# A change to a kernel

A Trainium2 kernel in raw Bass. Each change is traced through the code before it is run; then its result is given, and at the end why.

## The inputs

From the reference program:

~~~python
kernel_name = 'mk_flamingo_gated_d2_seqx_r4_31cad4'
~~~

The reference program's inputs, by name, type and shape:

~~~text
x: float32 [4, 512, 512]
ctx_512: float32 [4, 512, 128]
g_xattn: float32 [2]
g_ffn: float32 [2]
L0_xattn_W_k: float32 [128, 128]
L0_xattn_b_k: float32 [128]
L0_xattn_ln_gamma: float32 [512]
L0_xattn_ln_beta: float32 [512]
L0_ffn_gate_kernel: float32 [512, 32]
L0_ffn_gate_proj: float32 [32, 512, 192]
L0_ffn_up_proj: float32 [32, 512, 192]
L0_ffn_down_proj: float32 [32, 192, 512]
L1_xattn_Wq: float32 [2048, 512]
L1_xattn_w_kc_q: float32 [16, 128, 384]
L1_xattn_w_kc_kv: float32 [16, 128, 128]
L1_xattn_W_qr: float32 [16, 384, 64]
L1_xattn_W_kr: float32 [16, 128, 64]
L1_xattn_Wo: float32 [512, 2048]
L1_ffn_input_ids: int32 [4, 256]
L1_ffn_gate_w: float32 [16, 512]
L1_ffn_gate_b: float32 [16]
L1_ffn_W1: float32 [16, 352, 512]
L1_ffn_W3: float32 [16, 352, 512]
L1_ffn_W2: float32 [16, 512, 352]
L1_ffn_Ws1: float32 [352, 512]
L1_ffn_Ws3: float32 [352, 512]
L1_ffn_Ws2: float32 [512, 352]
~~~

## The kernel

This version passes the check below. Parts that the changes do not touch are left out, as marked.

~~~python
from contextlib import ExitStack
import concourse.bass as bass
from concourse import mybir
F32 = mybir.dt.float32
F32R = mybir.dt.float32r
I32 = mybir.dt.int32
U32 = mybir.dt.uint32
ALU = mybir.AluOpType
ACT = mybir.ActivationFunctionType
AX_X = mybir.AxisListType.X
ds = bass.ds
P = 128
B = 4
S = 512
T = B * S
D = 512
DC = D // P
NT = T // P
SJ = S // P
# ... lines 20 to 24 left out
TILE = 256
SUB = TILE // P
passed = []
def until(eng, sem, value):
    eng.wait_ge(sem, value)
    if not isinstance(value, int):
        eng.sem_inc(passed[0], 1)
class Steps:
    def __init__(self, eng, sem, base=0):
        self.eng, self.sem, self.base, self.n = eng, sem, base, 0
# ... lines 35 to 37 left out
    def settle(self):
        until(self.eng, self.sem, self.base + self.n)
# ... lines 40 to 46 left out
    def sem(name):
        made.append(nc.alloc_semaphore(name=prefix + name))
        return made[-1]
# ... lines 50 to 54 left out
def constants(nc, mem, sem, g_in):
# ... lines 56 to 58 left out
    before = mem("before", [P, P])
    mhalf = mem("mhalf", [P, NT])
# ... lines 61 to 65 left out
    with nc.Block() as block:
# ... lines 67 to 79 left out
        def _(dve):
            dve.memset(ones[:], 1.0).then_inc(ready, 1)
            dve.memset(mhalf[:], -0.5).then_inc(ready, 1)
# ... lines 83 to 92 left out
def first_layer_attention(nc, cst, X, x_in, ctxT_in, wkT_in, bk_in, gamma_in, beta_in, gk_in, xn_dram, tab_dram,
                          running, to_clear, K=8, E=32):
    with ExitStack() as ctx:
        def mem(name, shape, dt=F32):
            return ctx.enter_context(nc.sbuf_tensor("a_" + name, shape, dt))
        def bank(name):
            return ctx.enter_context(nc.psum_tensor("a_" + name, [P, 512], F32))
        sem = semaphores(nc, ctx, "a_")
        M = SJ * K
        wkT, brow, bcol = mem("wkT", [P, C]), mem("brow", [P, C]), mem("bcol", [P, 1])
        gamma, beta = mem("gamma", [P, S]), mem("beta", [P, S])
# ... lines 104 to 108 left out
        sim = mem("sim", [P, SJ, S])
        stats, mv = mem("stats", [P, SJ, 6]), mem("mv", [P, SJ, 2])
        ve, rstd, nbias = mem("ve", [P, SJ]), mem("rstd", [P, SJ]), mem("nbias", [P, SJ])
# ... lines 112 to 133 left out
        var_r, rstd_r, nb_r = sem("var_ready"), sem("rstd_ready"), sem("nbias_ready")
        n_r, tr_r, trs_r = sem("rows_normal"), sem("transposed"), sem("transposes_kept")
        kvp_r, kv_r, kvTp_r, kvT_r = sem("kv_made"), sem("kv_kept"), sem("kvT_made"), sem("kvT_kept")
        outp_r, outT_r, simp_r = sem("out_made"), sem("out_kept"), sem("sim_made")
        sn_r, sg_r, top_r, e_r = sem("sim_normal"), sem("sim_scaled"), sem("top_ready"), sem("exp_ready")
# ... lines 139 to 141 left out
        rows_out, tab_init, tab_out, iota_r = sem("rows_out"), sem("tab_init"), cst["a_table_out"], sem("iota")
# ... lines 143 to 148 left out
        with nc.Block() as block:
            @block.sync
            def _(sp):
# ... lines 152 to 155 left out
                sp.dma_start(gamma[:], gamma_in.partition_broadcast(P)).then_inc(consts_in, 16)
# ... lines 157 to 161 left out
                sp.dma_start(tab_dram[0:E * T, :].rearrange("(p c) w -> p (c w)", p=P),
                             init[:].rearrange("p c w -> p (c w)")).then_inc(tab_init, 16)
                sp.wait_ge(zeros_r, 1)
                sp.dma_start(xn_dram[T:T + P, :], zeros[:]).then_inc(tab_init, 16)
                with sp.Fori(0, B) as b:
                    until(sp, kvTp_r, b)
                    until(sp, kvp_r, b)
                    sp.dma_start(ctxT[:], ctxT_in[ds(b, 1)].rearrange("a d l -> (a d) l")).then_inc(ctx_in, 16)
                    for rows in to_clear:
                        for j in range(SJ):
                            sp.dma_start(rows[0:T, :].rearrange("(n p) d -> n p d", p=P)[ds(SJ * b + j, 1)].rearrange(
                                "a p d -> (a p) d"), zeros[:]).then_inc(cleared, 16)
                    until(sp, n_r, 8 * b + 8)
                    sp.dma_start(xnv[ds(b, 1)].rearrange("a p j d -> (a p) j d"), N[:]).then_inc(rows_out, 16)
                for rows in to_clear:
                    sp.dma_start(rows[T:T + P, :], zeros[:]).then_inc(cleared, 16)
                sp.wait_ge(rows_out, 16 * B)
                sp.wait_ge(tab_init, 32)
                sp.wait_ge(cleared, 16 * (NT + 1) * len(to_clear))
            @block.scalar
            def _(act):
                act.wait_ge(consts_in, 96)
                with act.Fori(0, B) as b:
                    def normalise(half):
                        until(act, nb_r, 3 * b + (1 if half == 0 else 3))
                        if half == 0:
                            until(act, rows_out, 16 * b)
                            until(act, tr_r, 8 * b)
                        else:
                            until(act, tr_r, 8 * b + 4)
                        for j in range(SJ):
                            act.activation(N[:, j, :], X[:, ds(SJ * b + j, 1), :].rearrange("p a d -> p (a d)"),
                                           ACT.Identity, bias=nbias[:, j:j + 1],
                                           scale=rstd[:, j:j + 1]).then_inc(n_r, 1)
                    def keep_transposes(half):
                        if half == 1:
# ... lines 198 to 200 left out
                        for c in (1, 3):
                            until(act, tr_r, 8 * b + 4 * half + c + 1)
                            act.activation(NT_[:, c, :], tr[1][:, :], ACT.Copy).then_inc(trs_r, 1)
# ... lines 204 to 208 left out
                    act.activation(outT[:], outp[:], ACT.Copy).then_inc(outT_r, 1)
                    until(act, nb_r, 3 * b + 2)
                    until(act, x_r, 4 * b)
                    for j in range(SJ):
                        act.activation(sim[:, j, :], simp[j][:], ACT.Identity, bias=nbias[:, j:j + 1],
                                       scale=rstd[:, j:j + 1]).then_inc(sn_r, 1)
                    for j in range(SJ):
                        until(act, top_r, 4 * b + j + 1)
                        act.activation(sim[:, j, :], sim[:, j, :], ACT.Exp, bias=top[:, j:j + 1],
# ... lines 218 to 221 left out
                    act.activation(w8[:], w8[:], ACT.Exp).then_inc(w8_r, 1)
            @block.gpsimd
            def _(pool):
                pool.iota(iota_e[:], [[1, E]], base=0, channel_multiplier=0).then_inc(iota_r, 1)
                pool.iota(e16[:], [[0, SJ], [T // P, E]], base=0, channel_multiplier=0).then_inc(iota_r, 1)
                pool.iota(ids[:], [[P, SJ], [0, K]], base=0, channel_multiplier=1).then_inc(iota_r, 1)
                pool.iota(init[:, :, 0], [[0, P * 4]], base=T, channel_multiplier=1).then_inc(init_r, 1)
                pool.memset(init[:, :, 1], 0).then_inc(init_r, 1)
                with pool.Fori(0, B) as b:
                    def power(n):
                        until(pool, var_r, 3 * b + n)
                        pool.tensor_tensor(rstd[:], ve[:], cst["mhalf"][:, 0:SJ], ALU.pow).then_inc(rstd_r, 1)
                    power(1)
                    power(2)
                    for j in range(SJ):
                        until(pool, sn_r, 4 * b + j + 1)
                        pool.tensor_tensor(sim[:, j, :], sim[:, j, :], gamma[:], ALU.mult).then_inc(sg_r, 1)
                    power(3)
                    pool.wait_ge(tab_init, 32)
                    until(pool, route_r, b + 1)
                    pool.wait_ge(tab_init, 32)
                    for m in range(M):
                        j, k = divmod(m, K)
                        pool.indirect_dma_start(
                            out=tab_dram, out_offset=bass.IndirectOffsetOnAxis(ap=slot[:, m:m + 1], axis=0),
                            in_=entry[:, j, k, :], in_offset=None).then_inc(tab_out, 16)
                pool.wait_ge(tab_out, 16 * M * B)
            @block.tensor
            def _(pe):
                pe.wait_ge(consts_in, 96)
                with pe.Fori(0, B) as b:
                    def transposes(half):
                        until(pe, n_r, 8 * b + 4 * half + 4)
                        for c in range(DC):
                            if c >= 2:
                                until(pe, trs_r if c % 2 else dve_tr, 4 * b + 2 * half + 1)
                            elif half == 1 or c == 1:
# ... lines 259 to 261 left out
                            mm.then_inc(tr_r, 1)
# ... lines 263 to 281 left out
                    until(pe, sn_r, 4 * b)
# ... lines 283 to 299 left out
            def _(dve):
# ... lines 301 to 307 left out
                with dve.Fori(0, B) as b:
                    step = Steps(dve, dve_s, b * DVE_A)
                    def moments(half, src):
# ... lines 311 to 323 left out
                        dve.engine_nop().then_inc(var_r, 1)
# ... lines 325 to 328 left out
                        dve.scalar_tensor_tensor(nbias[:], mv[:, :, 0], -1.0, rstd[:], ALU.mult,
                                                 ALU.mult).then_inc(nb_r, 1)
# ... lines 331 to 347 left out
                    for j in range(SJ):
# ... lines 349 to 352 left out
                        dve.tensor_scalar(top[:, j:j + 1], top[:, j:j + 1], -1.0, None, ALU.mult).then_inc(top_r, 1)
# ... lines 354 to 373 left out
                    dve.tensor_tensor(w8[:], logit8[:], logit8[:, :, 0:1].to_broadcast([P, SJ, 8]),
                                      ALU.subtract).then_inc(d8_r, 1)
# ... lines 376 to 383 left out
                    for j in range(SJ):
                        nxt = pref[:, j + 1, :] if j + 1 < SJ else running[:]
# ... lines 386 to 419 left out
def plan_tiles(nc, cst, running, bounds, cols, plan_dram, tab_dram, table, E=32):
    with ExitStack() as ctx:
        def mem(name, shape, dt=F32):
            return ctx.enter_context(nc.sbuf_tensor("p_" + name, shape, dt))
        sem = semaphores(nc, ctx, "p_")
# ... lines 425 to 429 left out
        expert, first, col = mem("expert", [P, 1]), mem("first", [P, 1]), mem("col", [P, 1])
# ... lines 431 to 434 left out
        with nc.Block() as block:
# ... lines 436 to 442 left out
            def _(dve):
# ... lines 444 to 454 left out
                step(dve.tensor_tensor_scan(upto[:, 1:E + 1], cst["ones"][:, 0:E], ntile[:], 0.0, ALU.mult, ALU.add))
# ... lines 456 to 463 left out
                step(dve.tensor_reduce(expert[:], past[:], AX_X, ALU.add))
                step(dve.tensor_tensor(pastn[:], past[:], ntile[:], ALU.mult))
                step.settle()
                step(dve.tensor_reduce(first[:], pastn[:], AX_X, ALU.add))
                step.settle()
                step(dve.tensor_tensor(first[:], tile_f[:], first[:], ALU.subtract))
                step(dve.tensor_scalar(expert[:], expert[:], float(T // P), None, ALU.mult))
                step.settle()
                step(dve.scalar_tensor_tensor(col[:], first[:], float(SUB), expert[:], ALU.mult, ALU.add))
                step.settle()
                step(dve.tensor_scalar(col_i[:], col[:], float(E * T // P - SUB), None, ALU.min))
# ... lines 475 to 485 left out
def experts(nc, cst, name, xn_dram, accs, table, gu_in, dn_in, chunks, pieces, bounds, cols, n_tiles, pairs, tail):
    with ExitStack() as ctx:
        def mem(nm, shape, dt=F32):
            return ctx.enter_context(nc.sbuf_tensor(name + nm, shape, dt))
        def bank(nm, dt=F32):
# ... lines 491 to 497 stand in the diff
        dn_lo = [mem(f"dn_lo{i}", [P, NQ, D], F32R) for i in (0, 1)]
        x = mem("x", [P, SUB, D], F32R)
        x_hi, x_lo = mem("x_hi", [P, DC, TILE], F32R), mem("x_lo", [P, DC, TILE], F32R)
        sg, h = mem("sg", [P, NQ, TILE]), mem("h", [P, NQ, TILE])
        h_hi, h_lo = mem("h_hi", [P, NQ, TILE], F32R), mem("h_lo", [P, NQ, TILE], F32R)
        y, warm = mem("y", [P, SUB, D]), mem("warm", [1, 1])
        gidx, sidx, sw = mem("gidx", [P, SUB], I32), mem("sidx", [P, SUB], I32), mem("sw", [P, SUB])
# ... lines 505 to 511 stand in the diff
        dn_r, y_r = sem("down_made"), sem("y_ready")
        sidx_r, added = sem("sidx"), [cst[f"{name}rows_added{s}"] for s in range(SUB)]
        dve_s = sem("dve")
        dynamic = not isinstance(bounds, list)
        def span(eng, e):
            if not dynamic:
                return (bounds[e], bounds[e + 1]) if isinstance(e, int) else (e, e + 1)
            return (eng.value_load(bounds[0:1, ds(e, 1)], min_val=0, max_val=n_tiles - 1),
                    eng.value_load(bounds[0:1, ds(e + 1, 1)], min_val=1, max_val=n_tiles))
        def each_expert(eng, body):
            with eng.Fori(0, pairs) as i:
                body(2 * i, 0, False)
                body(2 * i + 1, 1, False)
            for e in tail:
# ... lines 526 to 549 stand in the diff
                def column(g):
                    if dynamic:
                        return pool.value_load(cols[0:1, ds(g, 1)], min_val=0, max_val=table.shape[1] - SUB)
                    return g * SUB
                def gather(g, c):
                    pool.tensor_copy(gidx[:], table[:, ds(c, SUB), 0]).then_inc(gidx_r, 1)
                    until(pool, gidx_r, g + 1)
                    for s in range(SUB):
                        pool.indirect_dma_start(
                            out=x[:, s, :].bitcast(F32), out_offset=None, in_=xn_dram,
                            in_offset=bass.IndirectOffsetOnAxis(ap=gidx[:, s:s + 1], axis=0)).then_inc(x_in, 16)
                gather(0, column(0))
                pool.wait_ge(tr_r, 1)
# ... lines 563 to 576 stand in the diff
                        pool.indirect_dma_start(
                            out=accs[s], out_offset=bass.IndirectOffsetOnAxis(ap=sidx[:, s:s + 1], axis=0),
                            in_=y[:, s, :], in_offset=None, compute_op=ALU.add).then_inc(added[s], 16)
                until(pool, x_in, 16 * SUB * (end + 2))
                for s in range(SUB):
# ... lines 582 to 632 stand in the diff
                        dve.tensor_tensor(h[0:rows, q, :], gup[chunks[uc][2]][up:up + rows, 0:TILE],
                                          sg[up:up + rows, q, :], ALU.mult).then_inc(h_r, 1)
                        until(dve, h_r, NQ * g + q + 1)
                        dve.tensor_copy(h_hi[0:rows, q, :], h[0:rows, q, :]).then_inc(dve_s, 1)
# ... lines 637 to 648 stand in the diff
            def _(pe):
                def transposes(g):
                    until(pe, x_in, 16 * SUB * (g + 1))
                    until(pe, xlo_r, 2 * g)
                    for c in range(DC):
                        for s in range(SUB):
# ... lines 655 to 661 stand in the diff
                        if bk in owner:
                            until(pe, h_r, NQ * g + owner[bk] + 1)
                        owner[bk] = piece_of[n]
                        for c in range(DC):
                            w_hi, w_lo = gu_hi[parity][:, c, at:at + cols_n], gu_lo[parity][:, c, at:at + cols_n]
                            out = gup[bk][0:cols_n, 0:TILE]
                            pe.matmul(out, w_hi, x_hi[:, c, :], start=(c == 0), stop=False)
                            pe.matmul(out, w_hi, x_lo[:, c, :], start=False, stop=False)
                            mm = pe.matmul(out, w_lo, x_hi[:, c, :], start=False, stop=(c == DC - 1))
# ... lines 671 to 676 stand in the diff
                            a_hi = h_hi[0:rows, q, s * P:(s + 1) * P]
                            a_lo = h_lo[0:rows, q, s * P:(s + 1) * P]
                            w_hi, w_lo = dn_hi[parity][0:rows, q, :], dn_lo[parity][0:rows, q, :]
                            pe.matmul(dnp[s][:], a_hi, w_hi, start=(q == 0), stop=False)
                            pe.matmul(dnp[s][:], a_hi, w_lo, start=False, stop=False)
                            mm = pe.matmul(dnp[s][:], a_lo, w_hi, start=False, stop=(q == NQ - 1))
                            if q == NQ - 1:
                                mm.then_inc(dn_r, 1)
                piece_of = {}
# ... lines 686 to 693 stand in the diff
PIECES_A = [(64, 0, 0, 0, 64), (128, 1, 0, 2, 0)]
CHUNKS_B = [(0, 128, 0), (128, 128, 1), (256, 128, 2), (384, 128, 3), (512, 96, 0), (608, 96, 1)]
PIECES_B = [(128, 0, 0, 1, 0), (128, 2, 0, 3, 0), (96, 4, 0, 5, 0)]
H = 16
R = 64
# ... lines 699 to 701 left out
WR = P + D
def add_and_transpose(nc, cst, X, accs, ctx_in, cos_k, sin_k, xT_hi, xT_lo, kv, kvT_hi, kvT_lo):
    with ExitStack() as ctx:
        def mem(name, shape, dt=F32):
            return ctx.enter_context(nc.sbuf_tensor("t_" + name, shape, dt))
        sem = semaphores(nc, ctx, "t_")
        acc, N = mem("acc", [P, SUB, SJ, D]), mem("N", [P, SJ, D])
        stats, mv = mem("stats", [P, SJ, 6]), mem("mv", [P, SJ, 2])
        ve, rstd, nbias = mem("ve", [P, SJ]), mem("rstd", [P, SJ]), mem("nbias", [P, SJ])
# ... lines 711 to 714 left out
        tabs_in, acc_in, ctx_s, x_r, var_r, rstd_r, nb_r, n_r, tr_r, kv_r, kvp_r, hi_r, lo_r, khi_r, klo_r, dve_s = (
            sem(n) for n in ("tabs_in", "acc_in", "ctx_in", "x_added", "var", "rstd", "nbias", "rows_normal",
# ... lines 717 to 720 left out
        with nc.Block() as block:
            @block.sync
            def _(sp):
                sp.dma_start(cos[:], cos_k).then_inc(tabs_in, 16)
                sp.dma_start(sin[:], sin_k).then_inc(tabs_in, 16)
                with sp.Fori(0, B) as b:
                    until(sp, x_r, b)
                    for s in range(SUB):
                        sp.dma_start(acc[:, s, :, :],
                                     av[s][ds(b, 1)].rearrange("a p j d -> (a p) j d")).then_inc(acc_in, 16)
                    until(sp, kv_r, b)
                    sp.dma_start(c_in[:], cv[ds(b, 1)].rearrange("a p j c -> (a p) j c")).then_inc(ctx_s, 16)
            @block.gpsimd
            def _(pool):
                with pool.Fori(0, B) as b:
                    until(pool, var_r, b + 1)
                    pool.tensor_tensor(rstd[:], ve[:], cst["mhalf"][:, 0:SJ], ALU.pow).then_inc(rstd_r, 1)
            @block.scalar
            def _(act):
                with act.Fori(0, B) as b:
                    until(act, nb_r, b + 1)
                    until(act, tr_r, DC * b)
                    for j in range(SJ):
                        act.activation(N[:, j, :], X[:, ds(SJ * b + j, 1), :].rearrange("p a d -> p (a d)"),
                                       ACT.Identity, bias=nbias[:, j:j + 1], scale=rstd[:, j:j + 1]).then_inc(n_r, 1)
                    until(act, kvp_r, b + 1)
                    act.activation(kvT_hi[:, ds(S * b, S)], kvp[:], ACT.Copy).then_inc(khi_r, 1)
                    for c in range(DC):
                        until(act, tr_r, DC * b + c + 1)
                        act.activation(xT_hi[:, c, ds(S * b, S)], trp[c][:], ACT.Copy).then_inc(hi_r, 1)
            @block.tensor
            def _(pe):
                with pe.Fori(0, B) as b:
# ... lines 754 to 760 left out
                    for c in range(DC):
                        for j in range(SJ):
                            mm = pe.transpose(trp[c][:, j * P:(j + 1) * P], N[:, j, c * P:(c + 1) * P], cst["ident"][:])
                        mm.then_inc(tr_r, 1)
            @block.vector
            def _(dve):
                dve.wait_ge(tabs_in, 32)
                with dve.Fori(0, B) as b:
# ... lines 769 to 773 left out
                    dve.scalar_tensor_tensor(xs, acc[:, 0, :, :], cst["tanhg"][:, 2:3], xs, ALU.mult, ALU.add).then_inc(x_r, 1)
# ... lines 775 to 781 left out
                    dve.tensor_scalar(ve[:], mv[:, :, 1], LN_EPS, None, ALU.add).then_inc(var_r, 1)
# ... lines 783 to 790 left out
                    dve.tensor_copy(kv[:, ds(SJ * b, SJ), :], t1[:]).then_inc(kv_r, 1)
                    until(dve, rstd_r, b + 1)
                    dve.scalar_tensor_tensor(nbias[:], mv[:, :, 0], -1.0, rstd[:], ALU.mult, ALU.mult).then_inc(nb_r, 1)
                    until(dve, khi_r, b + 1)
                    dve.tensor_tensor(kvT_lo[:, ds(S * b, S)], kvp[:], kvT_hi[:, ds(S * b, S)].bitcast(F32),
                                      ALU.subtract).then_inc(klo_r, 1)
                    for c in range(DC):
                        until(dve, hi_r, DC * b + c + 1)
                        dve.tensor_tensor(xT_lo[:, c, ds(S * b, S)], trp[c][:], xT_hi[:, c, ds(S * b, S)].bitcast(F32),
                                          ALU.subtract).then_inc(lo_r, 1)
                    assert step.n == STEPS
def second_layer_attention(nc, cst, X, ws_in, wqr_in, wr_in, cosT_in, sinT_in, xT_hi, xT_lo, kv, kvT_hi, kvT_lo):
    with ExitStack() as ctx:
        def mem(name, shape, dt=F32):
            return ctx.enter_context(nc.sbuf_tensor("s_" + name, shape, dt))
        sem = semaphores(nc, ctx, "s_")
# ... lines 807 to 840 left out
        def nxt(b, parity):
            return (b + 1, parity) if b + 1 < B else (0, 1 - parity)
        with nc.Block() as block:
            @block.sync
            def _(sp):
                sp.dma_start(cosT[:], cosT_in).then_inc(tabs_in, 16)
                sp.dma_start(sinT[:], sinT_in).then_inc(tabs_in, 16)
                def load(h, parity):
                    sp.dma_start(raw[:], ws_in[ds(h, 1)].rearrange("a p w -> (a p) w")).then_inc(raw_in, 16)
                    sp.dma_start(rawv[:], wr_in[ds(h, 1)].rearrange("a p w -> (a p) w")).then_inc(raw_in, 16)
                    sp.dma_start(wqr[parity][:], wqr_in[ds(h, 1)].rearrange("a p c r -> (a p) c r")).then_inc(wqr_s, 16)
# ... lines 852 to 874 left out
            def _(act):
                def split_w(h, parity):
                    until(act, raw_in, 32 * h + 32)
                    act.activation(w_hi[parity][:], raw[:], ACT.Copy).then_inc(whi_r, 1)
                def split_v(h, parity):
                    until(act, vp_r, h + 1)
                    act.activation(v_hi[parity][:], ap[:, 3, :], ACT.Copy).then_inc(vhi_r, 1)
                def queries(n):
                    until(act, qh_r, n + 1)
                    act.activation(qh_hi[:], bp[:, 0, :], ACT.Copy).then_inc(qhhi_r, 1)
                def keys(n):
                    until(act, k_r, n + 1)
                    act.activation(k2[:], ap[:, 2, :], ACT.Copy).then_inc(khi_r, 1)
                    until(act, q_r, n + 1)
                    act.activation(q3[0:R, :], ap[0:R, 1, :], ACT.Copy).then_inc(q3_r, 1)
                    act.activation(q2[0:R, :], ap[0:R, 1, :], ACT.Copy).then_inc(q2_r, 1)
                def step(n, h, b, parity, last, last_head):
                    until(act, row_r, n + 1)
                    act.activation(q3[R:R + 1, :], bp[0:1, 1, :], ACT.Copy, scale=-1.0).then_inc(m_r, 1)
# ... lines 894 to 900 left out
                    act.activation(c_hi[:], bp[:, 0, :], ACT.Copy).then_inc(chi_r, 1)
# ... lines 902 to 906 left out
                    for j in range(SJ):
                        until(act, out_r, SJ * n + j + 1)
                        act.activation(y[:, j, :], bp[:, j, :], ACT.Copy, scale=gsum[:, j:j + 1]).then_inc(y_r, 1)
# ... lines 910 to 917 left out
            def _(dve):
                def split_w(h, parity):
                    until(dve, whi_r, h + 1)
                    dve.tensor_tensor(w_lo[parity][:], raw[:], w_hi[parity][:].bitcast(F32),
                                      ALU.subtract).then_inc(wlo_r, 1)
                def split_v(h, parity):
                    until(dve, vhi_r, h + 1)
                    dve.tensor_tensor(v_lo[parity][:], ap[:, 3, :], v_hi[parity][:].bitcast(F32),
                                      ALU.subtract).then_inc(vlo_r, 1)
                def queries(n):
                    until(dve, qhhi_r, n + 1)
                    dve.tensor_tensor(qh_lo[:], bp[:, 0, :], qh_hi[:].bitcast(F32), ALU.subtract).then_inc(qhlo_r, 1)
                def rotate(n):
                    done = 8 * n
                    until(dve, big_r, QC * n + 2)
                    until(dve, q_r, n)
                    dve.tensor_tensor(q[:, 0, :], bp[:, 1, :], cosT[:, 0, :], ALU.mult).then_inc(dve_s, 1)
                    dve.tensor_tensor(t[:, 0, :], bp[:, 2, :], sinT[:, 0, :], ALU.mult).then_inc(dve_s, 1)
                    dve.tensor_tensor(q[:, 1, :], bp[:, 2, :], cosT[:, 1, :], ALU.mult).then_inc(dve_s, 1)
                    dve.tensor_tensor(t[:, 1, :], bp[:, 1, :], sinT[:, 1, :], ALU.mult).then_inc(dve_s, 1)
# ... lines 938 to 942 left out
                    half = P // 2
                    dve.tensor_tensor(q[:, 2, :], bp[:, 3, :], cosT[:, 2, :], ALU.mult).then_inc(dve_s, 1)
                    dve.tensor_tensor(t[0:half, 2, :], bp[half:P, 3, :], sinT[half:P, 2, :], ALU.mult).then_inc(dve_s, 1)
                    dve.tensor_tensor(t[half:P, 2, :], bp[0:half, 3, :], sinT[0:half, 2, :], ALU.mult).then_inc(dve_s, 1)
# ... lines 947 to 949 left out
                def keys(n):
                    until(dve, khi_r, n + 1)
                    dve.tensor_tensor(k3[0:R, :], ap[0:R, 2, :], k2[0:R, :].bitcast(F32),
                                      ALU.subtract).then_inc(klo_r, 1)
# ... lines 954 to 1068 left out
def second_attention_all(nc, cst, X, accs, ctx_in, cos_k, sin_k, ws_in, wqr_in, wr_in, cosT_in, sinT_in):
    with ExitStack() as ctx:
        def mem(name, shape, dt=F32):
            return ctx.enter_context(nc.sbuf_tensor(name, shape, dt))
# ... lines 1073 to 1077 left out
E2, K2, CAP = 16, 2, 256
COLS2 = E2 * CAP // P
TILES2 = E2 * CAP // TILE + T // TILE
def second_layer_routing(nc, cst, X, gw_in, bias_in, xn_dram, tab_dram, table):
    with ExitStack() as ctx:
        def mem(name, shape, dt=F32):
            return ctx.enter_context(nc.sbuf_tensor("r_" + name, shape, dt))
        sem = semaphores(nc, ctx, "r_")
        M = NT * K2
# ... lines 1087 to 1089 left out
        ve, rstd, nbias = mem("ve", [P, SJ]), mem("rstd", [P, SJ]), mem("nbias", [P, SJ])
# ... lines 1091 to 1117 left out
        with nc.Block() as block:
            @block.sync
            def _(sp):
# ... lines 1121 to 1123 left out
                sp.dma_start(tab_dram[0:E2 * CAP, :].rearrange("(p c) w -> p c w", p=P), init[:]).then_inc(init_s, 16)
                sp.wait_ge(zeros_r, 1)
                sp.dma_start(xn_dram[T:T + P, :], zeros[:]).then_inc(init_s, 16)
                with sp.Fori(0, B) as b:
                    until(sp, n_r, SJ * b + SJ)
                    sp.dma_start(xnv[ds(b, 1)].rearrange("a p j d -> (a p) j d"), N[:]).then_inc(rows_out, 16)
                sp.wait_ge(rows_out, 16 * B)
                sp.wait_ge(init_s, 32)
                sp.wait_ge(tab_out, 16 * M)
                sp.dma_start(table[:, 0:COLS2, :],
                             tab_dram[0:E2 * CAP, :].rearrange("(p c) w -> p c w", p=P)).then_inc(tab_in, 16)
                sp.wait_ge(tab_in, 16)
            @block.gpsimd
            def _(pool):
                pool.iota(iota_e[:], [[1, E2]], base=0, channel_multiplier=0).then_inc(iota_r, 1)
                pool.iota(e2[:], [[0, NT], [CAP // P, E2]], base=0, channel_multiplier=0).then_inc(iota_r, 1)
                pool.iota(ids[:], [[P, NT], [0, K2]], base=0, channel_multiplier=1).then_inc(iota_r, 1)
                pool.iota(spare[:], [[P, NT], [T, K2]], base=E2 * CAP, channel_multiplier=1).then_inc(iota_r, 1)
# ... lines 1142 to 1144 left out
                pool.memset(table[:, COLS2 + NT:COLS2 + NT + 2 * SUB, 0], 0).then_inc(iota_r, 1)
                with pool.Fori(0, B) as b:
                    until(pool, var_r, b + 1)
                    pool.tensor_tensor(rstd[:], ve[:], cst["mhalf"][:, 0:SJ], ALU.pow).then_inc(rstd_r, 1)
# ... lines 1149 to 1155 left out
                pool.wait_ge(tab_out, 16 * M)
            @block.scalar
            def _(act):
                with act.Fori(0, B) as b:
# ... lines 1160 to 1162 left out
                    for j in range(SJ):
                        act.activation(N[:, j, :], X[:, ds(SJ * b + j, 1), :].rearrange("p a d -> p (a d)"),
                                       ACT.Identity, bias=nbias[:, j:j + 1], scale=rstd[:, j:j + 1]).then_inc(n_r, 1)
                    until(act, lg_r, b)
                    for c in (0, 1):
                        until(act, tr_r, DC * b + c + 1)
                        act.activation(NTr[:, c, :], trp[c][:], ACT.Copy).then_inc(keep_a, 1)
# ... lines 1170 to 1176 left out
            def _(pe):
                pe.wait_ge(c_in, 32)
                with pe.Fori(0, B) as b:
# ... lines 1180 to 1182 left out
                    for c in range(DC):
                        for j in range(SJ):
                            mm = pe.transpose(trp[c][:, j * P:(j + 1) * P], N[:, j, c * P:(c + 1) * P], cst["ident"][:])
                        mm.then_inc(tr_r, 1)
# ... lines 1187 to 1199 left out
            def _(dve):
                dve.memset(zeros[:], 0.0).then_inc(zeros_r, 1)
                with dve.Fori(0, B) as b:
# ... lines 1203 to 1209 left out
                    dve.tensor_scalar(ve[:], mv[:, :, 1], LN_EPS, None, ALU.add).then_inc(var_r, 1)
                    until(dve, rstd_r, b + 1)
                    dve.scalar_tensor_tensor(nbias[:], mv[:, :, 0], -1.0, rstd[:], ALU.mult, ALU.mult).then_inc(nb_r, 1)
# ... lines 1213 to 1217 left out
                    dve.tensor_copy(lg[:, ds(SJ * b, SJ), :], lgp[:]).then_inc(lgk_r, 1)
                    assert step.n == STEPS
                step = Steps(dve, dve_s, STEPS * B)
                dve.wait_ge(lgk_r, B)
                dve.wait_ge(iota_r, 8)
                dve.scalar_tensor_tensor(u[:], lg[:], -1.0, lg[:], ALU.mult, ALU.min).then_inc(abs_r, 1)
# ... lines 1224 to 1307 left out
def add_and_store(nc, cst, X, accs, out):
    with ExitStack() as ctx:
        acc = ctx.enter_context(nc.sbuf_tensor("o_acc", [P, SUB, NT, D], F32))
        sem = semaphores(nc, ctx, "o_")
        acc_in = [sem(f"acc_in{b}") for b in range(B)]
# ... lines 1313 to 1315 left out
        with nc.Block() as block:
            @block.sync
            def _(sp):
                for b in range(B):
                    for s in range(SUB):
                        sp.dma_start(acc[:, s, SJ * b:SJ * (b + 1), :], av[s][b]).then_inc(acc_in[b], 16)
                for b in range(B):
                    sp.wait_ge(sum_r, b + 1)
                    sp.dma_start(ov[b], X[:, SJ * b:SJ * (b + 1), :]).then_inc(out_s, 16)
                sp.wait_ge(out_s, 16 * B)
            @block.vector
            def _(dve):
                for b in range(B):
                    dve.wait_ge(acc_in[b], 16 * SUB)
                    rows = slice(SJ * b, SJ * (b + 1))
# ... lines 1331 to 1333 left out
                    dve.scalar_tensor_tensor(X[:, rows, :], acc[:, 0, rows, :], cst["tanhg"][:, 3:4], X[:, rows, :],
                                             ALU.mult, ALU.add).then_inc(sum_r, 1)
def two_layers(nc, a, out):
    with ExitStack() as ctx:
        def mem(name, shape, dt=F32):
            return ctx.enter_context(nc.sbuf_tensor(name, shape, dt))
        def sem(name):
            return ctx.enter_context(nc.semaphore(name))
        def dram(name, shape, dt=F32):
            return nc.dram_tensor(name, shape, dt, kind="Internal").ap()
        cst = constants(nc, mem, sem, a["gates"])
# ... lines 1345 to 1347 left out
        X = mem("X", [P, NT, D])
        rows_a, rows_b = dram("rows_a", (T + P, D)), dram("rows_b", (T + P, D))
        sum_a, sum_b = ([dram(f"sum_{n}{s}", (T + P, D)) for s in range(SUB)] for n in "ab")
        tab_a, tab_b = dram("tab_a", (32 * T, 2), I32), dram("tab_b", (E2 * CAP + K2 * T, 2), I32)
        plan = dram("plan", (1, P), I32)
        with ExitStack() as first:
            def mem1(name, shape, dt=F32):
                return first.enter_context(nc.sbuf_tensor(name, shape, dt))
            running = mem1("running", [P, 32])
            first_layer_attention(nc, cst, X, a["x"], a["ctxT"], a["wkT"], a["b_k"], a["gamma"], a["beta"],
# ... lines 1358 to 1361 left out
            experts(nc, cst, "e_", rows_a, sum_a, table, a["gu_a"], a["dn_a"], CHUNKS_A, PIECES_A, bounds, cols,
                    97, 15, [30, 31])
        second_attention_all(nc, cst, X, sum_a, a["ctx"], a["cos_k"], a["sin_k"], a["heads"], a["heads_qr"],
                             a["heads_v"], a["cos_q"], a["sin_q"])
# ... lines 1366 to 1372 stand in the diff
    f = np.arange(length, dtype=np.float32)[:, None] * inv[None]
    return np.repeat(np.sin(f), 2, -1).astype(np.float32), np.repeat(np.cos(f), 2, -1).astype(np.float32)
def rope_tables(np, order):
    s, c = rope(np, S, Q)
# ... lines 1377 to 1385 left out
def kernel(**inputs):
# ... lines 1387 to 1398 left out
    dn_a = np.zeros((32, P, 2, D), np.float32)
# ... lines 1400 to 1403 left out
    dn_b = np.zeros((E2 + 1, 3 * P, D), np.float32)
    dn_b[:, :d1.shape[1]] = d1
    wq = v["L1_xattn_Wq"].reshape(H, P, DC, P).transpose(0, 3, 2, 1).reshape(H, P, D)
    wkr = v["L1_xattn_W_kr"]
    wo = v["L1_xattn_Wo"].reshape(D, H, P).transpose(1, 2, 0)
    cos_q, sin_q, cos_k, sin_k = rope_tables(np, order)
    arrays = {
        "x": lay(v["x"].reshape(T, D)),
# ... lines 1412 to 1416 left out
        "gamma": lay(v["L0_xattn_ln_gamma"]),
# ... lines 1418 to 1437 left out
~~~

## The check

Each version is built for the chip and then run in the instruction-level simulator with its race detector on. The run must end, and the outputs must be finite and agree with the reference within bounds. A version can fail by a data race, a semaphore race, a deadlock, NaN or inf, wrong values, a read of memory that it has not written, or a refusal by the build. The simulator fills memory that was never written with NaN and refuses most reads of bytes that still belong to an earlier tile.

## Change 1, to the kernel above

~~~diff
--- before.py
+++ after.py
@@ -491,7 +491,8 @@
             return ctx.enter_context(nc.psum_tensor(name + nm, [P, 512], dt))
         sem = semaphores(nc, ctx, name)
         W, NQ, NC = chunks[-1][0] + chunks[-1][1], len(pieces), len(chunks)
-        raw_gu, raw_dn = mem("raw_gu", [P, DC, W]), mem("raw_dn", [P, NQ, D])
+        raw_gu = [mem(f"raw_gu{i}", [P, DC, W]) for i in (0, 1)]
+        raw_dn = [mem(f"raw_dn{i}", [P, NQ, D]) for i in (0, 1)]
         gu_hi = [mem(f"gu_hi{i}", [P, DC, W], F32R) for i in (0, 1)]
         gu_lo = [mem(f"gu_lo{i}", [P, DC, W], F32R) for i in (0, 1)]
         dn_hi = [mem(f"dn_hi{i}", [P, NQ, D], F32R) for i in (0, 1)]
@@ -505,7 +506,7 @@
         gup = [bank(f"gu{i}") for i in range(4)]
         trp = [bank(f"tr{i}", F32R) for i in range(2)]
         dnp = [bank(f"dn{i}") for i in range(SUB)]
-        raw_in, hi_r, lo_r = sem("raw_in"), sem("weights_hi"), sem("weights_lo")
+        gu_s, dn_s, hi_r, gulo_r, dnlo_r = (sem("gu_in"), sem("dn_in"), sem("weights_hi"), sem("gu_lo"), sem("dn_lo"))
         gidx_r, x_in, tr_r = sem("gidx"), cst[name + "rows_in"], sem("transposed")
         xhi_r, xlo_r = sem("x_hi"), sem("x_lo")
         chunk_r, sg_r, h_r, hs_r = sem("chunk_made"), sem("silu_made"), sem("h_made"), sem("h_split")
@@ -526,24 +527,25 @@
                 body(e, e % 2, e == tail[-1])
         def each_tile(eng, e, body):
             first, end = span(eng, e)
-            if isinstance(first, int) and end == first + 1:
-                body(first)
-            elif not dynamic and not isinstance(e, int):
-                body(first)
-            else:
-                with eng.Fori(first, end) as g:
-                    body(g)
+            body(first, True)
+            if dynamic or isinstance(first, int) and end > first + 1:
+                with eng.Fori(first + 1, end) as g:
+                    body(g, False)
         with nc.Block() as block:
             @block.sync
             def _(sp):
-                def load(e):
-                    sp.dma_start(raw_gu[:], gu_in[ds(e, 1)].rearrange("a p c w -> (a p) c w")).then_inc(raw_in, 16)
-                    sp.dma_start(raw_dn[:], dn_in[ds(e, 1)].rearrange("a p q d -> (a p) q d")).then_inc(raw_in, 16)
+                def load(e, parity):
+                    sp.dma_start(raw_gu[parity][:],
+                                 gu_in[ds(e, 1)].rearrange("a p c w -> (a p) c w")).then_inc(gu_s, 16)
+                    sp.dma_start(raw_dn[parity][:],
+                                 dn_in[ds(e, 1)].rearrange("a p q d -> (a p) q d")).then_inc(dn_s, 16)
                 def expert(e, parity, last):
-                    if not last:
-                        until(sp, lo_r, e + 1)
-                        load(e + 1)
-                load(0)
+                    if not isinstance(e, int) or e + 2 <= tail[-1]:
+                        until(sp, gulo_r, 2 * e + 2)
+                        until(sp, dnlo_r, e + 1)
+                        load(e + 2, parity)
+                load(0, 0)
+                load(1, 1)
                 each_expert(sp, expert)
             @block.gpsimd
             def _(pool):
@@ -563,14 +565,14 @@
                 gather(1, column(1))
                 end = n_tiles if not dynamic else span(pool, tail[-1])[1]
                 with pool.Fori(0, end) as g:
+                    until(pool, tr_r, g + 2)
+                    gather(g + 2, column(g + 2))
                     c = column(g)
                     for s in range(SUB):
                         until(pool, added[s], 16 * g)
                     until(pool, y_r, SUB * g)
                     pool.tensor_copy(sidx[:], table[:, ds(c, SUB), 0]).then_inc(sidx_r, 1)
                     pool.tensor_copy(sw[:], table[:, ds(c, SUB), 1].bitcast(F32)).then_inc(sidx_r, 1)
-                    until(pool, tr_r, g + 2)
-                    gather(g + 2, column(g + 2))
                     until(pool, sidx_r, 2 * g + 2)
                     for s in range(SUB):
                         until(pool, y_r, SUB * g + s + 1)
@@ -582,51 +584,63 @@
                     until(pool, added[s], 16 * end)
             @block.scalar
             def _(act):
-                def split_weights(e, parity, done=None):
-                    until(act, raw_in, 32 * e + 32)
-                    if done is not None:
-                        until(act, dn_r, SUB * done)
-                    act.activation(gu_hi[parity][:], raw_gu[:], ACT.Copy).then_inc(hi_r, 1)
-                    act.activation(dn_hi[parity][:], raw_dn[:], ACT.Copy).then_inc(hi_r, 1)
+                def split_part(e, parity, part):
+                    until(act, gu_s if part < 2 else dn_s, 16 * e + 16)
+                    if part < 2:
+                        half = slice(part * DC // 2, (part + 1) * DC // 2)
+                        act.activation(gu_hi[parity][:, half, :], raw_gu[parity][:, half, :], ACT.Copy).then_inc(hi_r, 1)
+                    else:
+                        act.activation(dn_hi[parity][:], raw_dn[parity][:], ACT.Copy).then_inc(hi_r, 1)
                 def keep_x(g):
                     until(act, tr_r, g + 1)
                     until(act, chunk_r, NC * g)
                     for i in (0, 1):
                         act.activation(x_hi[:, 2 * i:2 * i + 2, :], trp[i][:].bitcast(F32), ACT.Copy).then_inc(xhi_r, 1)
-                def tile(g):
+                def tile(g, split):
                     act.activation(warm[0:1, 0:1], cst["ones"][0:1, 0:1], ACT.Silu)
+                    if split is not None:
+                        until(act, dn_r, SUB * g)
+                        split_part(*split, 0)
                     for q, (rows, gc, gp, uc, up) in enumerate(pieces):
+                        if q == 1 and split is not None:
+                            split_part(*split, 1)
                         until(act, chunk_r, NC * g + gc + 1)
                         act.activation(sg[up:up + rows, q, :], gup[chunks[gc][2]][gp:gp + rows, 0:TILE],
                                        ACT.Silu).then_inc(sg_r, 1)
                     keep_x(g + 1)
+                    if split is not None:
+                        split_part(*split, 2)
                     until(act, sidx_r, 2 * g + 2)
                     for s in range(SUB):
                         until(act, added[s], 16 * g)
                         until(act, dn_r, SUB * g + s + 1)
                         act.activation(y[:, s, :], dnp[s][:], ACT.Copy, scale=sw[:, s:s + 1]).then_inc(y_r, 1)
                 def expert(e, parity, last):
-                    if not last:
-                        split_weights(e + 1, 1 - parity, span(act, e)[0])
-                    each_tile(act, e, tile)
-                split_weights(0, 0)
+                    nxt = None if last else (e + 1, 1 - parity)
+                    each_tile(act, e, lambda g, first: tile(g, nxt if first else None))
+                for part in range(3):
+                    split_part(0, 0, part)
                 keep_x(0)
                 each_expert(act, expert)
             @block.vector
             def _(dve):
-                def split_weights(e, parity):
-                    until(dve, hi_r, 2 * e + 1)
-                    dve.tensor_tensor(gu_lo[parity][:], raw_gu[:], gu_hi[parity][:].bitcast(F32), ALU.subtract)
-                    until(dve, hi_r, 2 * e + 2)
-                    dve.tensor_tensor(dn_lo[parity][:], raw_dn[:], dn_hi[parity][:].bitcast(F32),
-                                      ALU.subtract).then_inc(lo_r, 1)
+                def split_part(e, parity, part):
+                    until(dve, hi_r, 3 * e + part + 1)
+                    if part < 2:
+                        half = slice(part * DC // 2, (part + 1) * DC // 2)
+                        dve.tensor_tensor(gu_lo[parity][:, half, :], raw_gu[parity][:, half, :],
+                                          gu_hi[parity][:, half, :].bitcast(F32), ALU.subtract).then_inc(gulo_r, 1)
+                    else:
+                        dve.tensor_tensor(dn_lo[parity][:], raw_dn[parity][:], dn_hi[parity][:].bitcast(F32),
+                                          ALU.subtract).then_inc(dnlo_r, 1)
                 def keep_x(g):
                     for i in (0, 1):
                         until(dve, xhi_r, 2 * g + i + 1)
                         dve.tensor_tensor(x_lo[:, 2 * i:2 * i + 2, :], trp[i][:].bitcast(F32),
                                           x_hi[:, 2 * i:2 * i + 2, :].bitcast(F32), ALU.subtract).then_inc(xlo_r, 1)
-                def tile(g):
+                def tile(g, split):
                     until(dve, dn_r, SUB * g)
+                    parts = [0, 1, 2] if split is not None else []
                     for q, (rows, gc, gp, uc, up) in enumerate(pieces):
                         until(dve, sg_r, NQ * g + q + 1)
                         until(dve, chunk_r, NC * g + uc + 1)
@@ -637,12 +651,16 @@
                         until(dve, dve_s, NQ * g + q + 1)
                         dve.tensor_tensor(h_lo[0:rows, q, :], h[0:rows, q, :], h_hi[0:rows, q, :].bitcast(F32),
                                           ALU.subtract).then_inc(hs_r, 1)
+                        if parts and q < NQ - 1:
+                            split_part(*split, parts.pop(0))
                     keep_x(g + 1)
+                    for part in parts:
+                        split_part(*split, part)
                 def expert(e, parity, last):
-                    if not last:
-                        split_weights(e + 1, 1 - parity)
-                    each_tile(dve, e, tile)
-                split_weights(0, 0)
+                    nxt = None if last else (e + 1, 1 - parity)
+                    each_tile(dve, e, lambda g, first: tile(g, nxt if first else None))
+                for part in range(3):
+                    split_part(0, 0, part)
                 keep_x(0)
                 each_expert(dve, expert)
             @block.tensor
@@ -655,7 +673,7 @@
                             at = (c % 2) * TILE + s * P
                             mm = pe.transpose(trp[c // 2][:, at:at + P], x[:, s, c * P:(c + 1) * P], cst["ident_r"][:])
                     mm.then_inc(tr_r, 1)
-                def tile(g, parity):
+                def tile(g, e, parity, first):
                     until(pe, xlo_r, 2 * g + 2)
                     owner = {}
                     for n, (at, cols_n, bk) in enumerate(chunks):
@@ -671,6 +689,8 @@
                         mm.then_inc(chunk_r, 1)
                     transposes(g + 1)
                     until(pe, y_r, SUB * g)
+                    if first:
+                        until(pe, dnlo_r, e + 1)
                     for q, (rows, *_) in enumerate(pieces):
                         until(pe, hs_r, NQ * g + q + 1)
                         for s in range(SUB):
@@ -686,8 +706,8 @@
                 for q, (_, gc, _, uc, _) in enumerate(pieces):
                     piece_of[gc] = piece_of[uc] = q
                 def expert(e, parity, last):
-                    until(pe, lo_r, e + 1)
-                    each_tile(pe, e, lambda g: tile(g, parity))
+                    until(pe, gulo_r, 2 * e + 2)
+                    each_tile(pe, e, lambda g, first: tile(g, e, parity, first))
                 transposes(0)
                 each_expert(pe, expert)
 CHUNKS_A = [(0, 128, 0), (128, 128, 1), (256, 128, 2)]
@@ -1366,7 +1386,7 @@
         table = mem("table_b", [P, COLS2 + NT + 2 * SUB, 2], I32)
         second_layer_routing(nc, cst, X, a["gate_w"], a["gate_b"], rows_b, tab_b, table)
         experts(nc, cst, "f_", rows_b, sum_b, table, a["gu_b"], a["dn_b"], CHUNKS_B, PIECES_B,
-                list(range(E2 + 1)) + [TILES2], None, TILES2, E2 // 2, [E2])
+                list(range(E2 + 1)) + [TILES2], None, TILES2, E2 // 2 - 1, [E2 - 2, E2 - 1, E2])
         add_and_store(nc, cst, X, sum_b, out)
 def rope(np, length, dim):
     inv = (1.0 / 10000.0 ** (np.arange(0, dim, 2, dtype=np.float32) / np.float32(dim))).astype(np.float32)
~~~

### Trace

1. The diff, in order.
- Buffers: `raw_gu` and `raw_dn` become pairs indexed by parity.
- Semaphores: `raw_in` and `lo_r` go; `gu_s`, `dn_s`, `gulo_r`, `dnlo_r` come.
- `each_tile`: body for `first` with flag True, then a loop from `first + 1`.
- SP: `load(0, 0)`, `load(1, 1)` up front; expert e loads e+2 after `gulo_r`, `dnlo_r`.
- Pool: `gather(g + 2)` moves to the head of the trip.
- ACT and DVE: weight splits cut into three parts and placed inside the first tile of each expert; `hi_r` counts 3 per expert.
- PE: waits `gulo_r` per expert and `dnlo_r` before the first down product.
- Call B: pairs 7, tail [14, 15, 16].

2. Space. In call B W = 704, so one `raw_gu` is 4·704·4 = 11264 bytes and one `raw_dn` is 3·512·4 = 6144, a growth of 17408. Printed large tensors: X 32768, raw 34816, gu 45056, dn 24576, x 4096, x_hi/x_lo 8192, sg/h 6144, h_hi/h_lo 6144, y 4096, together 165888. Against about 208 KiB (212992) there are some 46 KB for the small constants. PSUM keeps its 8 banks.

3. Loop bounds. Call A: pairs 15 covers e = 0..29, whose loads reach 31; e = 30 gives 32 <= 31, false, so nothing is read past 32 experts. Call B: e = 0..13 loads up to 15; tail 14 loads 16 with parity 0, and 16 % 2 = 0; 15 and 16 load nothing. `dn_b` has E2 + 1 = 17 entries. Tail 16 spans (16, 24): body(16), then 17..23. In call B each expert's tiles are covered once.

4. Could an expert of call A have no tile? `body(first, True)` would then run a tile belonging to its successor. The line that makes `ntile` is left out, so this stays unknown; the bounds 97 = 16384/256 + 32 + 1 fit several roundings. It carries no weight.

5. Pool order. Trip g waits `tr_r >= g + 2`, then gathers. Trip 0: PE does `transposes(1)` inside tile 0 after its chunks. Those need `h_r`, hence `sg_r`, `dn_r >= 0`, and nothing from `sidx` of tile 0. Middle trip g: ACT reaches tile g after y of g-1, which needs `sidx_r >= 2g` and `added[s] >= 16(g-1)`, both supplied by trip g-1 or earlier. No cycle forms. `x` and `gidx` are free once `tr_r` is g+2, since `transposes(g + 1)` waited for `x_in` at 32(g+2). The copies into `sidx` and `sw` retain `added[s] >= 16*g` and `y_r >= SUB*g`.

6. ACT splits. Part 0 for e+1 runs behind `until(act, dn_r, SUB * g)`, g being the first tile of e. All products of e-1 are then complete, so `gu_hi[1-parity]` and `dn_hi[1-parity]` are unread. DVE's tile starts with the same `dn_r` wait, which protects `gu_lo` and `dn_lo`. 

7. Do the interleaved parts block one another? NQ = 2: ACT issues part 0, silu 0, part 1, silu 1, keep_x, part 2. DVE does q0, part 0, q1, keep_x, parts 1 and 2. For e+1 = 1 DVE waits `hi_r` 4, 5, 6, produced in that order. NQ = 3: DVE takes parts 0 and 1 after q0 and q1, and part 1 is issued by ACT before silu 1. PE's `dnlo_r >= e + 1` is met by DVE in the previous expert's first tile, or at the start for e = 0. Waiting runs forward only.

8. Raw buffer reuse. SP waits `gulo_r >= 2e + 2` and `dnlo_r >= e + 1` before writing `raw_gu[parity]` and `raw_dn[parity]`. DVE incremented these after reading raw, and it had waited on `hi_r`, so ACT's reads are finished too. At e = 0: `gulo_r` 2, `dnlo_r` 1. Closed. The column half slices 0:2 and 2:4 cover DC = 4.

9. Who can meet `until(act, gu_s, 16 * e + 16)`? At e = 0 it asks for 16. SP issues `load(0, 0)` and `load(1, 1)` back to back, and both `raw_gu` DMAs carry `.then_inc(gu_s, 16)`. No SP wait lies between them. `dn_s` has the same shape. Does queue order save it? The Trainium skill's page "DMA: Bandwidth & Descriptors" says that a DMA's 16 arrives as up to 16 separate increments from engines finishing independently, that completion is not FIFO per issuing engine, and that two DMAs in flight on one semaphore let an early-engine count from the later one satisfy the wait for the earlier. So `gu_s >= 16` can pass on, say, 12 increments of load 0 and 4 of load 1, while ACT reads `raw_gu[0]`.

10. Is it closed in steady state? Expert 0's SP body waits `gulo_r >= 2`, which needs only `gu_s >= 16`. It then issues load 2, while load 1 may be in flight, since nothing orders load 1's completion before it. ACT's wait for 32 (e = 1) can thus be met by increments of load 2. The same holds at a middle e: load e+2 is guarded by splits of e, not by the landing of e+1. In the old code `load(e + 1)` followed `lo_r >= e + 1`, which implied that every earlier load had landed, so the count was unambiguous. The double buffer removed this. One semaphore per parity is absent here, in contrast to `added[s]` and to `acc_in[b]` in `add_and_store`, where partial counts of concurrent DMAs are kept apart.

11. Other shared counts: `x_in` gets two DMAs per gather but is waited at full 32 multiples, and the next gather is issued only after `tr_r`. `hi_r`, `gulo_r` and `dnlo_r` each have one engine as producer, in order, incremented on completion.

12. Weighing. Buffers, bounds and wait cycles hold. The one fault is the ambiguous wait on `gu_s` (and `dn_s`), present from the first split of call A on every schedule, because the two loads are issued with nothing between. A detector of waits that different increments can meet should stop there. The same hole exposes a data race on `raw_gu[0]`, but the wait itself is met first. The forecast is a semaphore race.

Verdict before the run: it fails with a semaphore race (chance of passing: 9 in 100).

### Result

The version failed with a semaphore race.

~~~text
SemaphoreRace: Activation (I-1336) waits for semaphore $113 e_gu_in >= 16, which can be met by SP (I-1105) (incremented it to 16) and also by SP (I-1107) (incremented it to 32): on hardware the wait may pass after either.
~~~

## Trying a fix

Steps 9 and 10 found it: Activation's wait for `gu_in` ($113) >= 16 is for `load(0, 0)` (I-1105), yet SP's I-1107 from `load(1, 1)` raises the same semaphore. Each parity needs its own count; `dn_s` has the same slip and gets the same cure.

~~~diff
--- before.py
+++ after.py
@@ -507,5 +507,6 @@
         trp = [bank(f"tr{i}", F32R) for i in range(2)]
         dnp = [bank(f"dn{i}") for i in range(SUB)]
-        gu_s, dn_s, hi_r, gulo_r, dnlo_r = (sem("gu_in"), sem("dn_in"), sem("weights_hi"), sem("gu_lo"), sem("dn_lo"))
+        gu_s, dn_s = [sem(f"gu_in{i}") for i in (0, 1)], [sem(f"dn_in{i}") for i in (0, 1)]
+        hi_r, gulo_r, dnlo_r = sem("weights_hi"), sem("gu_lo"), sem("dn_lo")
         gidx_r, x_in, tr_r = sem("gidx"), cst[name + "rows_in"], sem("transposed")
         xhi_r, xlo_r = sem("x_hi"), sem("x_lo")
@@ -537,7 +538,7 @@
                 def load(e, parity):
                     sp.dma_start(raw_gu[parity][:],
-                                 gu_in[ds(e, 1)].rearrange("a p c w -> (a p) c w")).then_inc(gu_s, 16)
+                                 gu_in[ds(e, 1)].rearrange("a p c w -> (a p) c w")).then_inc(gu_s[parity], 16)
                     sp.dma_start(raw_dn[parity][:],
-                                 dn_in[ds(e, 1)].rearrange("a p q d -> (a p) q d")).then_inc(dn_s, 16)
+                                 dn_in[ds(e, 1)].rearrange("a p q d -> (a p) q d")).then_inc(dn_s[parity], 16)
                 def expert(e, parity, last):
                     if not isinstance(e, int) or e + 2 <= tail[-1]:
@@ -586,5 +587,5 @@
             def _(act):
                 def split_part(e, parity, part):
-                    until(act, gu_s if part < 2 else dn_s, 16 * e + 16)
+                    until(act, (gu_s if part < 2 else dn_s)[parity], 8 * e + 8 * (2 - parity))
                     if part < 2:
                         half = slice(part * DC // 2, (part + 1) * DC // 2)
~~~

On one parity, expert e is load e // 2 + 1, so the target is 8e + 16 for even e and 8e + 8 for odd e: 16, 16, 32, 32. Load e+2 follows `gulo_r` and `dnlo_r`, hence Activation's waits for e. The last targets are 256 in call A and 144 in call B. Two more semaphores per call should fit. The remaining risk is a hidden fault, chiefly an expert of call A without a tile, since the `ntile` line is left out. Chance of passing: 80 in 100.

The patched version passed the check.

The run confirms the per-parity counts in both calls; a chip was not used. The patch cures the fault: a load on a parity is issued after Activation's full-count wait for the previous one there. No order is added, and the overlap of the two loads, the three-part splits and the early gather stay, at the price of two more semaphores per call. The expert without a tile rested on left-out lines and did not show.

## Why change 1 failed

The deciding rule is on the skill page "DMA: Bandwidth & Descriptors": a DMA's 16 comes from up to 16 engines finishing independently, and two DMAs in flight on one semaphore can fill each other's count. Before the change, `until(sp, lo_r, e + 1)` kept the next pair of loads behind the full count of both earlier loads, 32 * e + 32.

A chip can be harmed: ACT may read parts of `raw_gu[0]` before they land. The page reports stale partitions on trn2.

The trace in hindsight. The forecast was right. Step 9 decided it, and step 10 correctly extends the hole to later experts.

Step 5 is false for call A where it says of the chunks "Those need `h_r`": `CHUNKS_A` uses banks 0, 1 and 2 once each and `owner = {}` starts each tile, so that wait occurs only in call B, where banks 0 and 1 recur. The no-cycle finding stands.

Step 4 rested on left-out lines and said so. The data race on `raw_gu[0]` in step 12 comes from the same hole, which the patched version closes. Its pass supports steps 2, 3, 6, 7 and 8 in the simulator.

To carry over. When a load buffer is doubled so that two DMAs can be in flight, check whether both increment one semaphore. A wait for the first one's 16 is safe if each in-flight slot has its own semaphore, or the next DMA is issued after the earlier one's full count.
